# A change to a kernel

A Trainium2 kernel in raw Bass. Each change is traced through the code before it is run; then its result is given, and at the end why.

## The inputs

From the reference program:

~~~python
kernel_name = 'mk_decoder_preln_d1_seqx_r4_e7ee21'
~~~

The reference program's inputs, by name, type and shape:

~~~text
x: float32 [4, 1024, 256]
ctx_1024: float32 [4, 77, 256]
mask_BxSxS2_ik0: int32 [4, 1024, 77]
L0_attn_qkv_w: float32 [768, 256]
L0_attn_qkv_b: float32 [768]
L0_attn_out_w: float32 [256, 256]
L0_attn_out_b: float32 [256]
L0_xattn_Wq: float32 [256, 256]
L0_xattn_bq: float32 [256]
L0_xattn_Wk: float32 [256, 256]
L0_xattn_bk: float32 [256]
L0_xattn_Wv: float32 [256, 256]
L0_xattn_bv: float32 [256]
L0_xattn_Wo: float32 [256, 256]
L0_xattn_bo: float32 [256]
L0_ffn_index_b: int32 [512]
L0_ffn_index_t: int32 [512]
L0_ffn_sw1: float32 [128, 256]
L0_ffn_sb1: float32 [128]
L0_ffn_sw2: float32 [128, 256]
L0_ffn_sb2: float32 [128]
L0_ffn_sw3: float32 [256, 128]
L0_ffn_sb3: float32 [256]
L0_ffn_s_ln_g: float32 [128]
L0_ffn_s_ln_b: float32 [128]
L0_ffn_sg_w: float32 [1, 256]
L0_ffn_sg_b: float32 [1]
L0_ffn_eg_w: float32 [8, 256]
L0_ffn_eg_b: float32 [8]
L0_ffn_exp_bias: float32 [8]
L0_ffn_ew1: float32 [8, 128, 256]
L0_ffn_eb1: float32 [8, 128]
L0_ffn_ew2: float32 [8, 128, 256]
L0_ffn_eb2: float32 [8, 128]
L0_ffn_ew3: float32 [8, 256, 128]
L0_ffn_eb3: float32 [8, 256]
L0_ffn_sel_ln_g: float32 [128]
L0_ffn_sel_ln_b: float32 [128]
~~~

## The kernel

This version passes the check below. Parts that the changes do not touch are left out, as marked.

~~~python
from collections import namedtuple
from contextlib import ExitStack
import concourse.bass as bass
from concourse import mybir
F32 = mybir.dt.float32
BF16 = mybir.dt.bfloat16
I32 = mybir.dt.int32
U32 = mybir.dt.uint32
ALU = mybir.AluOpType
ACT = mybir.ActivationFunctionType
P = 128
NB, S, D = 4, 1024, 256
TPB = S // P
NT = NB * TPB
CH = D // P
NH, HD = 16, 16
HC = NH // CH
HV = HD + 1
RG = 4
KX = 77
HF = 128
NE = 8
MT = 512 // P
EPS = 1e-6
LN_EPS = 1e-5
FAR = 3e38
LOW = 1e30
XSCALE = 1.0 / 16.0
GT = 4
NG = NT // GT
GW = GT * P
AHEAD = 8
BLOCKS = (2, 3, 0, 1)
NS = NT + 5
NBLK = MT + NE - 1
NMG = -(-NBLK // GT)
LAST = NG + NMG - 1
def wait(eng, sem, value):
    if value > 0:
        eng.wait_ge(sem, value)
def decoder_block(nc, A):
    ctx = ExitStack()
    with ctx:
        def sb(name, shape, dt=F32):
            return ctx.enter_context(nc.sbuf_tensor(name, shape, dt))
        def sem(name):
            return ctx.enter_context(nc.semaphore(name))
        ident = sb("ident", [P, P])
        ident16 = sb("ident16", [P, P], BF16)
        causal = sb("causal", [P, P])
# ... lines 51 to 109 left out
        vp = sb("vp", [P, 3, NH // 2, 96])
        k_tok = sb("k_tok", [P, 2, D])
        state = sb("state", [P, 3, CH, 2, HD])
        rden_t = sb("rden_t", [P, 2, D])
        s_t = sb("s_t", [P, RG, 4, P])
# ... lines 115 to 124 left out
        def kt(slot, ch):
            return arena[:, slot, ch * GW:(ch + 1) * GW]
        def qall(slot, ch):
            return arena[:, slot, (CH + ch) * GW:(CH + ch + 1) * GW]
        def qpar(slot, ch, par):
            k = 2 * CH + 2 * ch + par
            return arena[:, slot, k * GW:(k + 1) * GW]
        def qpair(slot, ch):
            k = 2 * CH + 2 * ch
            return arena[:, slot, k * GW:(k + 2) * GW].rearrange("p (s n) -> p s n", s=2)
        def ksum(slot, ch):
            return arena[:, 2, (CH * slot + ch) * GW:(CH * slot + ch + 1) * GW]
        def qkc(slot, ch):
            k = 2 * CH + CH * slot + ch
            return arena[:, 2, k * GW:(k + 1) * GW]
# ... lines 140 to 212 left out
        sbank = [ctx.enter_context(nc.psum_tensor(f"sbank{i}", [P, 512], F32)) for i in range(RG)]
        bank = [ctx.enter_context(nc.psum_tensor(f"bank{i}", [P, 512], F32)) for i in range(4)]
# ... lines 215 to 269 left out
        def tok(t):
            return slice((t % GT) * P, (t % GT + 1) * P)
        def starts(t):
            return t % TPB == 0
        def is_tile(t):
            return 0 <= t < NT
        def is_group(n):
            return 0 <= n < NG
        def is_moe(n):
            return NG <= n <= LAST
        def blocks_of(k):
            return range(GT * k, min(GT * k + GT, NBLK))
        def updates(t):
            return t - t // TPB
        @block.sync
        def _(sp):
            def load(dst, src, done):
                sp.dma_start(dst, src).then_inc(done, 16)
            def wide(name, n=P):
                return A[name].partition_broadcast(n)
            def chunks(name):
                return A[name].rearrange("(c p) n -> p c n", p=P)
# ... lines 292 to 322 left out
            for t in range(NT):
                sp.wait_ge(x2_ready, t + 1)
                sp.dma_start(rows_v[t], x[:, t, :]).then_inc(rows_stored[t // GT], 16)
            def store_out(g):
                sp.wait_ge(out_ready, GT * (g + 1))
                sp.dma_start(out_v[g], x[:, g * GT:(g + 1) * GT, :]).then_inc(out_stored, 16)
# ... lines 329 to 343 left out
        def _(pe):
            def transpose(dst, src):
                return pe.transpose(dst, src, ident[:, :])
            def tr_h1(t, dst):
                wait(pe, h1_ready, t + 1)
                for ch in range(CH):
                    mm = transpose(dst[:, ch * P:(ch + 1) * P], h1[:, t % 2, ch * P:(ch + 1) * P])
                mm.then_inc(t1_done, 1)
            def qk_block(g, blk, dst):
                wait(pe, h1t_ready, GT * (g + 1))
                cb = BLOCKS[blk]
                for ch in range(CH):
                    mm = pe.matmul(dst[:, :], w_qkv[:, ch, cb * P:(cb + 1) * P], h1t[:, g % 3, ch, :],
                                   start=(ch == 0), stop=(ch == CH - 1))
                mm.then_inc(qk_done, 1)
            def values(t):
                wait(pe, h1t_ready, t + 1)
                for ch in range(CH):
                    mm = pe.matmul(bank[0][:, 0:D], h1t[:, (t // GT) % 3, ch, tok(t)], w_qkv[:, ch, 2 * D:3 * D],
                                   start=(ch == 0), stop=(ch == CH - 1))
                mm.then_inc(v_done, 1)
            def scores(t):
                slot = (t // GT) % 2
                wait(pe, qk_ready, 4 * (t // GT) + 2)
                wait(pe, qpar_ready, 4 * (t // GT + 1))
                wait(pe, s_masked, 2 * t)
                wait(pe, s_copied, 2 * t)
                for ch in range(CH):
                    for r in range(RG):
                        rows = slice(32 * r, 32 * r + 32)
                        both = sbank[r][:, 2 * ch * P:2 * (ch + 1) * P].rearrange("p (s n) -> p s n", s=2)
                        mm = pe.matmul(both, kt(slot, ch)[rows, tok(t)], qpair(slot, ch)[rows, :, tok(t)],
                                       start=True, stop=True)
                mm.then_inc(s_done, 1)
            def from_state(t):
                slot = (t // GT) % 2
                wait(pe, h1t_ready, min(t + 1 + AHEAD + 1, NT))
                wait(pe, x2_ready, t - 2)
                wait(pe, state_ready, 2 * updates(t - 1) + 2)
                for ch in range(CH):
                    for r in range(RG):
                        rows = slice(32 * r, 32 * r + 32)
                        pe.matmul(bank[3][rows, ch * P:(ch + 1) * P],
                                  state[rows, (t - 1) % 3, ch, :, :].rearrange("p s e -> p (s e)"),
                                  qall(slot, ch)[rows, tok(t)], start=(ch == 0), stop=False, skip_group_check=True)
            def numerators(t):
                wait(pe, h1t_ready, min(t + 1 + AHEAD + 1, NT))
                wait(pe, x2_ready, t - 2)
                first = starts(t)
                wait(pe, s_masked, 2 * t + 2)
                wait(pe, s_pooled, 2 * t + 2)
                wait(pe, v_ready, t + 1)
                for ch in range(CH):
                    for par in range(2):
                        for r in range(RG):
                            head = HC * ch + 2 * r + par
                            v_of = vp[:, t % 3, head // 2, 32 * par:32 * par + 32]
                            mm = pe.matmul(bank[3][32 * r:32 * r + 32, ch * P:(ch + 1) * P], v_of,
                                           s_t[:, r, 2 * ch + par, :], start=(first and ch + par == 0),
                                           stop=(ch + par == 2), skip_group_check=True)
                mm.then_inc(num_done, 1)
            def step(pe, i):
                K, M, B, F, V = i, i - 1, i - 3, i + AHEAD, i + 1
                g = i // GT + 1
                if is_tile(M):
                    scores(M)
                if is_tile(B):
                    wait(pe, h2_ready, B + 1)
                    wait(pe, pt_ready, B)
                    for ch in range(CH):
                        mm = transpose(bank[1][:, ch * P:(ch + 1) * P], h2[:, B % 2, ch * P:(ch + 1) * P])
                    mm.then_inc(t2_done, 1)
                if is_tile(F):
                    wait(pe, x2_ready, i - 3)
                    tr_h1(F, bank[3])
                if g < NG:
                    wait(pe, x1_ready, i - 1)
                    wait(pe, v_ready, i + 1)
                    qk_block(g, i % GT, bank[0])
                if is_tile(K):
                    wait(pe, qk_ready, 4 * (K // GT) + 2)
                    if is_tile(B):
                        wait(pe, h2t_ready, B + 1)
                    for ch in range(CH):
                        mm = transpose(bank[1][:, ch * P:(ch + 1) * P], kt((K // GT) % 2, ch)[:, tok(K)])
                    mm.then_inc(ktr_done, 1)
                if is_tile(K):
                    wait(pe, qkc_ready, 2 * (K // GT) + 2)
                    wait(pe, den_ready, K)
                    wait(pe, state_ready, 2 * updates(K))
                    for ch in range(CH):
                        mm = pe.matmul(bank[2][:, ch * P:(ch + 1) * P], same_head[:, :], qkc((K // GT) % 2, ch)[:, tok(K)],
                                       start=True, stop=True, skip_group_check=True)
                    mm.then_inc(den_done, 1)
                if is_tile(M) and not starts(M):
                    from_state(M)
                if is_tile(V):
                    wait(pe, qk_ready, min(4 * NG, 4 * g + i % GT + 1))
                    wait(pe, x1_ready, i - 1)
                    values(V)
                if is_tile(K) and (K + 1) % TPB:
                    wait(pe, ktok_ready, K + 1)
                    wait(pe, den_ready, K + 1)
                    wait(pe, v_ready, K + 1)
                    for ch in range(CH):
                        for r in range(RG):
                            col = D + ch * 2 * HD
                            v_of = vp[:, K % 3, RG * ch + r, :].rearrange("p (s e) -> p s e", s=2)[:, :, 0:HD]
                            mm = pe.matmul(bank[2][32 * r:32 * r + 32, col:col + 2 * HD],
                                           k_tok[:, K % 2, ch * P + 32 * r:ch * P + 32 * r + 32], v_of,
                                           start=True, stop=True, skip_group_check=True)
                    mm.then_inc(st_done, 1)
                if is_tile(B):
                    if is_tile(K):
                        wait(pe, ktok_ready, K + 1)
                    wait(pe, h2t_ready, B + 1)
                    off = (B // TPB) * KX
                    for ch in range(CH):
                        mm = pe.matmul(bank[1][:, 0:KX], h2t[:, B % 2, ch, :], w_score[:, ch, off:off + KX],
                                       start=(ch == 0), stop=(ch == CH - 1))
                    mm.then_inc(sc_done, 1)
                if is_tile(M):
                    numerators(M)
                if i >= NT:
                    to_features(pe, i - NT)
                    gate_products(pe, i - NT - 1)
                if is_tile(B):
                    wait(pe, exp_done, B + 1)
                    transpose(bank[1][0:KX, 0:P], prob[:, B % 2, :]).then_inc(ptr_done, 1)
                if is_tile(M):
                    wait(pe, attn_ready, M + 1)
                    if is_tile(V):
                        wait(pe, v_ready, V + 1)
                    for ch in range(CH):
                        mm = pe.matmul(bank[0][:, 0:D], attn_t[:, M % 2, ch, :], w_out[:, ch, :],
                                       start=(ch == 0), stop=(ch == CH - 1))
                    mm.then_inc(out_done, 1)
                if is_tile(B):
                    wait(pe, pt_ready, B + 1)
                    if is_tile(M):
                        wait(pe, attn_ready, M + 1)
                    pe.matmul(bank[3][:, 0:D], prob_t[:, B % 2, :], w_value[0:KX, B // TPB, :], start=True, stop=True)\
                        .then_inc(px_done, 1)
                if i >= NT:
                    y_products(pe, i - NT - 2)
            def prep(pe):
                pe.wait_ge(w_x_in, 16 * 7)
                pe.wait_ge(qk_ready, 4)
                for n, (w, out) in enumerate(((w_xk, 0), (w_xv, 2))):
                    for fo in range(CH):
                        for ec in range(CH):
                            mm = pe.matmul(sbank[out + fo][:, 0:NB * KX], w[:, ec, fo * P:(fo + 1) * P],
                                           ctx_t[:, ec, :], start=(ec == 0), stop=(ec == CH - 1))
                        mm.then_inc(prep_pe, 1)
# ... lines 498 to 521 left out
                pe.matmul(sbank[1][:, D:2 * D], mean128[:, :], w_3c[:, :], start=False, stop=True,
                          skip_group_check=True).then_inc(prep_pe, 1)
            def to_features(pe, n):
                if is_group(n):
                    wait(pe, s_masked, 2 * NT)
                    wait(pe, s_copied, 2 * NT)
                    wait(pe, h3_ready, 2 * (n + 1))
                    wait(pe, h3_pooled, 2 * (n + 1))
                    wait(pe, h3t_ready, 2 * n)
                    for ch in range(CH):
                        for j in range(GT):
                            mm = transpose(sbank[ch][:, j * P:(j + 1) * P], h3[:, j, ch * P:(ch + 1) * P])
                    mm.then_inc(t3_done, 1)
                elif is_moe(n):
                    wait(pe, h3t_ready, 2 * n)
                    pe.wait_ge(hs_loaded[n - NG], 16)
                    for ch in range(CH):
                        for j, b in enumerate(blocks_of(n - NG)):
                            mm = transpose(sbank[ch][:, j * P:(j + 1) * P], hs_in[:, b, ch * P:(ch + 1) * P])
                    mm.then_inc(t3_done, 1)
            def gate_products(pe, n, expert=None):
                if is_group(n):
                    wait(pe, h3t_ready, 2 * (n + 1))
                    wait(pe, th_ready, n)
                    wait(pe, z_ready, n)
                    for blk in range(2):
                        for ch in range(CH):
                            mm = pe.matmul(sbank[2 + blk][:, :], w_12[:, ch, blk * HF:(blk + 1) * HF], h3t[:, n % 2, ch, :],
                                           start=(ch == 0), stop=(ch == CH - 1))
                        mm.then_inc((x1_done, x12_done)[blk], 1)
                elif is_moe(n):
                    k = n - NG
                    wait(pe, h3t_ready, 2 * (n + 1))
                    wait(pe, th_ready, NG)
                    wait(pe, z_ready, NG)
                    wait(pe, mz_ready, 2 * k)
                    for j, b in enumerate(blocks_of(k)):
                        dst = sbank[2 + j // 2][:, (j % 2) * D:(j % 2 + 1) * D]
                        for ch in range(CH):
                            w = we_12[:, bass.ds(expert[b], 1), ch, :].rearrange("p o n -> p (o n)")
                            pe.matmul(dst, h3t[:, n % 2, ch, j * P:(j + 1) * P], w, start=(ch == 0), stop=False)
                        mm = pe.matmul(dst, block_hot[:, b:b + 1].to_broadcast([NE, P]), be_12[:, :], start=False, stop=True)
                        if j == 1:
                            mm.then_inc(mxa_done, 1)
                    mm.then_inc(x12_done, 1)
            def z_features(pe, n):
                if is_moe(n):
                    k = n - NG
                    wait(pe, mz_ready, 2 * (k + 1))
                    wait(pe, zmv_ready, NT)
                    wait(pe, mzt_ready, k)
                    for j, b in enumerate(blocks_of(k)):
                        mm = transpose(bank[0][:, j * P:(j + 1) * P], m_z[:, j, :])
                    mm.then_inc(mztr_done, 1)
            def y_products(pe, n, expert=None):
                if is_group(n):
                    wait(pe, x1_ready, NT)
                    wait(pe, den_ready, NT)
                    wait(pe, pt_ready, NT)
                    wait(pe, z_ready, n + 1)
# ... lines 582 to 600 left out
            def expert_bias(pe):
                pe.wait_ge(w_moe_in, 16 * 9)
                pe.wait_ge(cols_ready, 2)
                wait(pe, x2_ready, NT)
                for e in range(NE):
                    mm = pe.matmul(bank[3][0:NE, 0:D], lnb_cols[:, e, :], we_3[:, e, :], start=(e == 0),
                                   stop=(e == NE - 1))
                mm.then_inc(be3_pe, 1)
            def expert_means(pe, part):
                wait(pe, be3_ready, 1)
                wait(pe, w3e_ready, part)
                pe.matmul(bank[3][:, :], g_wide[:, :], we_3[:, 2 * part:2 * part + 2, :], start=True, stop=True)\
                    .then_inc(wmean_pe, 1)
            def route_features(pe, half):
                wait(pe, w3e_ready, 4)
                wait(pe, hg_ready, 2 * half + 2)
                wait(pe, hgt_ready, half)
                for j in range(2):
                    for ch in range(CH):
                        mm = transpose(bank[3][:, (2 * j + ch) * P:(2 * j + ch + 1) * P],
                                       hg[:, 2 * half + j, ch * P:(ch + 1) * P])
                mm.then_inc(hgt_pe, 1)
            def route_logits(pe):
                pe.wait_ge(hgt_ready, 2)
                for m in range(MT):
                    for ch in range(CH):
                        mm = pe.matmul(bank[3][:, m * 16:m * 16 + NE + 1], hgt[:, m, ch, :], w_gate[:, ch, :],
                                       start=(ch == 0), stop=(ch == CH - 1))
                mm.then_inc(logit_pe, 1)
# ... lines 630 to 642 left out
            def onehot_features(pe):
                pe.wait_ge(rank_read, 1)
                for m in range(MT):
                    mm = transpose(bank[3][0:NE, m * P:(m + 1) * P], onehot[:, m, :])
                mm.then_inc(oht_pe, 1)
            def gathered_bias(pe, half):
                pe.wait_ge(oht_ready, 1)
                wait(pe, ga_ready, 2 * half)
                for j in range(2):
                    mm = pe.matmul(bank[3][:, j * D:(j + 1) * D], onehot_t[:, 2 * half + j, :], be_3[:, :],
                                   start=True, stop=True)
                mm.then_inc(gbe_done, 1)
# ... lines 655 to 710 left out
        def _(act):
            def copy(dst, src):
                return act.activation(dst, src, ACT.Copy)
            def flat(t):
                return t.rearrange("p c n -> p (c n)")
            def norm_h1(t, mean_rstd, rstd):
                wait(act, t1_done, t - 1)
                act.activation(h1[:, t % 2, :], x[:, t, :], ACT.Identity, bias=mean_rstd, scale=rstd)\
                    .then_inc(h1_ready, 1)
            def evict_h1(t, src):
                wait(act, t1_done, t + 1)
                copy(h1t[:, (t // GT) % 3, :, tok(t)], src[:, 0:D].rearrange("p (c n) -> p c n", c=CH))\
                    .then_inc(h1t_ready, 1)
            def parities(g, ch):
                for par in range(2):
                    wait(act, qk_ready, 4 * g + 3 + ch)
                    wait(act, s_done, GT * (g - 1))
                    act.activation(qpar(g % 2, ch, par), qall(g % 2, ch), ACT.Identity, scale=parity[:, par:par + 1])\
                        .then_inc(qpar_ready, 1)
            def step(act, i):
                K, M, B, F = i, i - 1, i - 3, i + AHEAD
                g, blk = i // GT + 1, i % GT
                if is_tile(F):
                    if i == 0:
                        act.wait_ge(first_chain, 16)
                        norm_h1(F, nr_first[:, AHEAD:AHEAD + 1], r_first[:, AHEAD:AHEAD + 1])
                    else:
                        wait(act, nr_ready, i)
                        norm_h1(F, nr[:, i - 1, 0:1], rr[:, i - 1, 0:1])
                if is_tile(M):
                    for r in range(2):
                        wait(act, s_done, M + 1)
                        wait(act, num_done, M)
                        copy(flat(s_t[:, r, :, :]), sbank[r][:, :]).then_inc(s_copied, 1)
                if is_tile(B):
                    wait(act, t2_done, B + 1)
                    wait(act, sc_done, B - 1)
                    copy(flat(h2t[:, B % 2]), bank[1][:, 0:D]).then_inc(h2t_ready, 1)
                if i >= NT:
                    evict_features(i - NT)
                if is_tile(F):
                    evict_h1(F, bank[3])
                if is_tile(K):
                    wait(act, ktr_done, K + 1)
                    wait(act, st_done, updates(K - 1))
                    copy(k_tok[:, K % 2, :], bank[1][:, 0:D]).then_inc(ktok_ready, 1)
                if g < NG and blk >= 2:
                    parities(g, blk - 2)
                if is_tile(B):
                    wait(act, nmx_ready, B + 1)
                    wait(act, ptr_done, B - 1)
                    wait(act, rsum_done, B - 1)
                    act.activation(prob[:, B % 2, :], sc[:, B % 2, :], ACT.Exp, bias=nmx[:, B % 2:B % 2 + 1], scale=XSCALE,
                                   accum_out=psum_[:, B % 2:B % 2 + 1]).then_inc(exp_done, 1)
                    wait(act, ptr_done, B + 1)
                    wait(act, px_done, B - 1)
                    copy(prob_t[:, B % 2, :], bank[1][0:KX, 0:P]).then_inc(pt_ready, 1)
                if i == NT - 2:
                    norm_h3(0)
                if i >= NT:
                    norm_h3(i - NT + 1)
                    gates(i - NT - 1)
            def prep(act):
# ... lines 774 to 779 left out
                for eo in range(CH):
                    act.wait_ge(prep_pe, 5 + eo)
                    copy(w_score[:, eo, :], sbank[eo][:, 0:NB * KX]).then_inc(prep_act, 1)
                act.wait_ge(prep_pe, 7)
                copy(c_score[:, :], sbank[2][:, 0:NB * KX]).then_inc(prep_act, 1)
            def norm_h3(G):
                if not is_group(G):
                    return
                for j in range(2):
                    t = GT * G + j
                    s = t + 4
                    wait(act, nr_ready, s + 1)
                    wait(act, v_done, NT - GT)
                    wait(act, t3_done, G)
                    wait(act, x2_ready, t + 1)
                    act.activation(h3[:, j, :], x[:, t, :], ACT.Identity, bias=nr[:, s, 2:3], scale=rr[:, s, 2:3])\
                        .then_inc(h3_ready, 1)
            def evict_features(n):
                if is_group(n) or is_moe(n):
                    size = P * (GT if is_group(n) else len(blocks_of(n - NG)))
                    for ch in range(CH):
                        wait(act, t3_done, n + 1)
                        wait(act, x12_done, n - 1)
                        copy(h3t[:, n % 2, ch, 0:size], sbank[ch][:, 0:size]).then_inc(h3t_ready, 1)
            def gates(n):
                if is_group(n):
                    wait(act, x1_done, n + 1)
                    wait(act, u_ready, n)
                    act.activation(hx, sbank[2][:, :], ACT.Identity, bias=hb_1[:, 0:1], scale=0.5).then_inc(hx_ready, 1)
                    wait(act, z_ready, n)
                    act.wait_ge(hx_ready, n + 1)
# ... lines 811 to 823 left out
            def evict_z(n):
                if is_moe(n):
                    k = n - NG
                    size = P * len(blocks_of(k))
                    wait(act, mztr_done, k + 1)
                    wait(act, y_done, GT * (n - 1))
                    copy(z_t[:, n % 2, 0:size], bank[0][:, 0:size]).then_inc(mzt_ready, 1)
            def evict_routed(half):
                act.wait_ge(hgt_pe, half + 1)
                copy(hgt[:, 2 * half:2 * half + 2, :, :].rearrange("p m c n -> p (m c n)"), bank[3][:, :])\
                    .then_inc(hgt_ready, 1)
            act.dma_start(ident[:, :], A["ident"]).then_inc(ident_in, 16)
            act.dma_start(w_qkv[:, :, :], A["w_qkv"].rearrange("(c p) n -> p c n", p=P)).then_inc(w_qkv_in, 16)
            act.dma_start(causal[:, :], A["causal"]).then_inc(consts_in, 16)
            act.dma_start(parity[:, :], A["parity"]).then_inc(consts_in, 16)
            act.dma_start(own_wide[:, :], A["own_head"]).then_inc(consts_in, 16)
# ... lines 840 to 874 left out
        def _(dve):
            def heads(t):
                return t.rearrange("p (a s e) -> p a s e", s=2, e=HD)
            def qk_evict(n, src):
                g, blk = n // 4, n % 4
                wait(dve, qk_done, n + 1)
                wait(dve, s_done, GT * (g - 1))
                wait(dve, num_done, GT * (g - 2))
                cb = BLOCKS[blk]
                dst = kt(g % 2, blk) if blk < 2 else qall(g % 2, blk - 2)
                dve.tensor_scalar(dst, src[:, :], b_qk[:, cb:cb + 1], EPS, ALU.add, ALU.max).then_inc(qk_ready, 1)
            def v_evict(t):
                wait(dve, v_done, t + 1)
                wait(dve, num_done, t - 2)
                v_of = vp[:, t % 3].rearrange("p a (s e) -> p a s e", s=2)[:, :, :, 0:HD]
                dve.tensor_tensor(v_of, heads(bank[0][:, 0:D]), heads(b_v[:, :]), ALU.add).then_inc(v_ready, 1)
            def sum_keys(g, ch):
                wait(dve, qk_ready, 4 * g + ch + 1)
                wait(dve, ksum_ready, 2 * g + ch - 1)
                wait(dve, qkc_ready, 2 * g - 2)
                before = 0.0 if g % 2 == 0 else ksum((g - 1) % 2, ch)[:, GW - 1:GW]
                dve.tensor_tensor_scan(ksum(g % 2, ch), kt(g % 2, ch), zero1[:, 0:1].to_broadcast([P, GW]), before,
                                       ALU.add, ALU.add).then_inc(ksum_ready, 1)
            def by_queries(g, ch):
                wait(dve, qk_ready, 4 * g + 3 + ch)
                wait(dve, ksum_ready, 2 * g + ch + 1)
                wait(dve, den_done, GT * (g - 1))
                dve.tensor_tensor(qkc(g % 2, ch), ksum(g % 2, ch), qall(g % 2, ch), ALU.mult).then_inc(qkc_ready, 1)
            def new_state(t):
                u = updates(t)
                wait(dve, st_done, u + 1)
                wait(dve, num_done, t - 2)
                wait(dve, state_ready, 2 * u)
                added = bank[2][:, D:D + CH * 2 * HD].rearrange("p (c s e) -> p c s e", c=CH, s=2)
                for par in range(2):
                    own = parity[:, par:par + 1]
                    now = state[:, t % 3, :, par, :]
                    if starts(t):
                        dve.tensor_scalar(now, added[:, :, par, :], own, None, ALU.mult).then_inc(state_ready, 1)
                    else:
                        dve.scalar_tensor_tensor(out=now, in0=added[:, :, par, :], scalar=own,
                                                 in1=state[:, (t - 1) % 3, :, par, :], op0=ALU.mult, op1=ALU.add)\
                            .then_inc(state_ready, 1)
            def step(dve, i):
                K, M, X1, B, X2, V, L = i, i - 1, i - 2, i - 3, i - 4, i + 1, i + AHEAD + 1
                g = i // GT + 1
                if is_tile(X1):
                    wait(dve, out_done, X1 + 1)
                    wait(dve, x_biased, X1 + 1)
                    dve.tensor_tensor(x[:, X1, :], bank[0][:, 0:D], x[:, X1, :], ALU.add).then_inc(x1_ready, 1)
                norms = []
                if is_tile(L):
                    norms.append((0, L))
                if is_tile(X1):
                    norms.append((1, X1))
                if is_tile(X2):
                    norms.append((2, X2))
                    wait(dve, px_done, X2 + 1)
                    wait(dve, rsum_done, X2 + 1)
                    dve.scalar_tensor_tensor(out=x[:, X2, :], in0=bank[3][:, 0:D], scalar=rsum[:, X2 % 2:X2 % 2 + 1],
                                             in1=x[:, X2, :], op0=ALU.mult, op1=ALU.add).then_inc(x2_ready, 1)
                if is_tile(M):
                    for r in range(2, RG):
                        wait(dve, s_done, M + 1)
                        wait(dve, num_done, M)
                        dve.tensor_tensor(s_t[:, r, :, :], sbank[r][:, :].rearrange("p (s q) -> p s q", s=4),
                                          causal[:, :].unsqueeze(1).to_broadcast([P, 4, P]), ALU.mult)\
                            .then_inc(s_masked, 1)
                for k, t in norms:
                    if k == 0:
                        wait(dve, x_in[t // GT], 16)
                    elif k == 1:
                        wait(dve, x1_ready, t + 1)
                    else:
                        wait(dve, x2_ready, t + 1)
                    wait(dve, mv_ready, i)
                    last = dve.bn_stats(stats[:, k, :], x[:, t, :])
                if norms:
                    last.then_inc(stat_done, 1)
                    wait(dve, stat_done, i + 1)
                    for k, t in norms:
                        last = dve.bn_aggr(mv[:, i, k, :], stats[:, k, :])
                    last.then_inc(mv_ready, 1)
                if i % GT == 0 and i // GT < NG:
                    G = i // GT
                    wait(dve, xbias_ready, G - 1)
                    wait(dve, max_done, GT * (G - 1))
                    dve.tensor_scalar(xbias[:, G % 2, :, :], xmask[:, GT * G:GT * (G + 1), :], 0, -FAR,
                                      ALU.is_equal, ALU.mult).then_inc(xmask_ready, 1)
                if g < NG:
                    qk_evict(4 * g + i % GT, bank[0])
                if is_tile(K):
                    wait(dve, den_done, K + 1)
                    wait(dve, attn_ready, K - 1)
                    dve.reciprocal(rden_t[:, K % 2, :], bank[2][:, 0:D]).then_inc(den_ready, 1)
                if is_tile(V):
                    v_evict(V)
                if is_tile(B):
                    dve.wait_ge(init_pool, 1)
                    dve.wait_ge(sc_done, B + 1)
                    wait(dve, exp_done, B - 1)
                    dve.wait_ge(xbias_ready, B // GT + 1)
                    dve.tensor_tensor_reduce(sc[:, B % 2, :], bank[1][:, 0:KX], xbias[:, (B // GT) % 2, B % GT, :], 1.0, -LOW,
                                             ALU.add, ALU.max, mx[:, B % 2:B % 2 + 1]).then_inc(max_done, 1)
                if is_tile(K) and (K + 1) % TPB:
                    new_state(K)
                if is_tile(B):
                    wait(dve, max_done, B + 1)
                    dve.tensor_scalar(nmx[:, B % 2:B % 2 + 1], mx[:, B % 2:B % 2 + 1], -XSCALE, None, ALU.mult)\
                        .then_inc(nmx_ready, 1)
                if is_tile(M):
                    wait(dve, num_done, M + 1)
                    wait(dve, den_ready, M + 1)
                    wait(dve, out_done, M - 1)
                    dve.scalar_tensor_tensor(out=attn_t[:, M % 2, :, :].rearrange("p c n -> p (c n)"),
                                             in0=rden_t[:, M % 2, :], scalar=1.0 / EPS, in1=bank[3][:, 0:D],
                                             op0=ALU.min, op1=ALU.mult).then_inc(attn_ready, 1)
                if is_tile(B):
                    wait(dve, exp_done, B + 1)
                    dve.reciprocal(rsum[:, B % 2:B % 2 + 1], psum_[:, B % 2:B % 2 + 1]).then_inc(rsum_done, 1)
                if i >= NT:
                    if i == NT + 1:
                        expert_constants()
                    at(i - NT - 1)
                if g < NG:
                    if i % GT in (1, 2):
                        sum_keys(g, i % GT - 1)
                    if i % GT == 3:
                        for ch in range(CH):
                            by_queries(g, ch)
            def prep(dve):
                dve.wait_ge(w_x_in, 16 * 7)
                dve.tensor_copy(bq_wide[:, :, :], b_xqkv[:, 0, :].unsqueeze(2).to_broadcast([P, CH, P]))\
                    .then_inc(prep_dve, 1)
                dve.wait_ge(w_ffn_in, 16 * 7)
                dve.tensor_copy(lnb_wide[:, :], ln_b[:, 0:1].to_broadcast([P, P])).then_inc(prep_dve, 1)
                dve.tensor_scalar(hb_1[:, :], b_12[:, 0:1], 0.5, None, ALU.mult)
                dve.tensor_scalar(w_3c[:, :], w_3[:, :], ln_g[:, 0:1], None, ALU.mult).then_inc(prep_dve, 1)
# ... lines 1013 to 1019 left out
                dve.tensor_tensor(y_bias[:, :], sbank[1][:, 0:D], b_3[:, :], ALU.add)
                dve.tensor_tensor(w_3c[:, :], w_3c[:, :], sbank[1][:, D:2 * D], ALU.subtract).then_inc(prep_dve, 1)
            def y_evict(n):
                if is_group(n):
# ... lines 1024 to 1031 left out
                elif is_moe(n):
                    k = n - NG
                    for j, b in enumerate(blocks_of(k)):
                        wait(dve, y_done, min(NT + b + 2 - b % 2, NT + NBLK))
                        wait(dve, mr_ready, k + 1)
                        dve.tensor_scalar(ys[:, b, :], bank[1 + j // 2][:, (j % 2) * D:(j % 2 + 1) * D],
# ... lines 1038 to 1081 left out
            def at(q):
                y_evict(q - 2)
                gated(q)
                z_variance(q - 1)
            def expert_constants():
                dve.wait_ge(w_moe_in, 16 * 9)
                dve.scalar_tensor_tensor(out=idx_f[:, :], in0=idx_b[:, :], scalar=float(S), in1=idx_t[:, :],
                                         op0=ALU.mult, op1=ALU.add).then_inc(idx_ready, 1)
                dve.tensor_copy(lnb_cols[:, :, :].rearrange("p a b -> p (a b)")[:, 0:NE * NE:NE + 1],
                                ln_b[:, 1:2].to_broadcast([P, NE])).then_inc(cols_ready, 1)
                dve.tensor_scalar(g_wide[:, :], ln_g[:, 1:2].to_broadcast([P, P]), 1.0 / HF, None, ALU.mult)\
                    .then_inc(cols_ready, 1)
                dve.tensor_copy(causal16[:, :], causal[:, :]).then_inc(cols_ready, 1)
                dve.tensor_tensor_scan(iota12[:, :], zero1[:, 0:1].to_broadcast([P, 12]),
                                       one1[:, 0:1].to_broadcast([P, 12]), -1.0, ALU.add, ALU.add).then_inc(cols_ready, 1)
                dve.wait_ge(idx_ready, 1)
                dve.tensor_copy(idx_u[:, :], idx_f[:, :]).then_inc(idx_ready, 1)
                dve.wait_ge(cols_ready, 4)
                dve.tensor_scalar(iota128[:, :], iota12[:, 0:MT], float(P), None, ALU.mult).then_inc(cols_ready, 1)
            def expert_bias():
                dve.wait_ge(be3_pe, 1)
                dve.tensor_tensor(be_3[:, :], bank[3][0:NE, 0:D], be_3[:, :], ALU.add).then_inc(be3_ready, 1)
            def expert_weights(part):
                dve.wait_ge(wmean_pe, part + 1)
                own = we_3[:, 2 * part:2 * part + 2, :].rearrange("p e n -> p (e n)")
                dve.scalar_tensor_tensor(out=own, in0=own, scalar=ln_g[:, 1:2], in1=bank[3][:, :],
                                         op0=ALU.mult, op1=ALU.subtract).then_inc(w3e_ready, 1)
            def gathered_stats():
                dve.wait_ge(gathered, 16 * MT)
                for m in range(MT):
                    dve.bn_stats(g_stats[:, m, :], g_x2[:, m, :]).then_inc(g_stat, 1)
                for m in range(MT):
                    dve.wait_ge(g_stat, m + 1)
                    dve.bn_aggr(g_mv[:, m, :], g_stats[:, m, :]).then_inc(g_agg, 1)
            def add_gate_bias():
                dve.wait_ge(logit_pe, 1)
                logits = bank[3][:, 0:MT * 16].rearrange("p (m n) -> p m n", m=MT)[:, :, 0:NE + 1]
                dve.tensor_tensor(logit[:, :, :], logits, b_gate[:, :].unsqueeze(1).to_broadcast([P, MT, NE + 1]),
                                  ALU.add).then_inc(logit_ready, 1)
            links = [0]
            def then_wait(ins):
                links[0] += 1
                ins.then_inc(gate_chain, 1)
                dve.wait_ge(gate_chain, links[0])
            def choose_experts():
                dve.wait_ge(elog_done, 1)
                then_wait(dve.tensor_scalar(e_log1[:, :, :], e_log[:, :, :], 1.0, None, ALU.add))
                then_wait(dve.reciprocal(score[:, :, :], e_log1[:, :, :]))
                then_wait(dve.tensor_tensor(pick[:, :, :], score[:, :, 0:NE],
                                            b_pick[:, :].unsqueeze(1).to_broadcast([P, MT, NE]), ALU.add))
# ... lines 1132 to 1137 left out
                then_wait(dve.tensor_copy(best_f[:, :], best_i[:, :, 0]))
                then_wait(dve.tensor_tensor(onehot[:, :, :], iota8[:, :].unsqueeze(1).to_broadcast([P, MT, NE]),
                                            best_f[:, :].unsqueeze(2).to_broadcast([P, MT, NE]), ALU.is_equal))
                dve.tensor_copy(onehot16[:, :, :], onehot[:, :, :]).then_inc(onehot_ready, 1)
            def choose_slots():
                dve.wait_ge(rank_pe, 1)
                ranks = bank[3][:, 0:MT * NE].rearrange("p (m e) -> p m e", m=MT)
                total = bank[3][:, MT * NE:(MT + 1) * NE]
                then_wait(dve.tensor_tensor(over[:, :, :], total.unsqueeze(2).to_broadcast([P, NE, MT]),
                                            iota128[:, :].unsqueeze(1).to_broadcast([P, NE, MT]), ALU.is_gt))
                then_wait(dve.tensor_reduce(blocks[:, :], over[:, :, :], mybir.AxisListType.X, ALU.add))
                then_wait(dve.tensor_tensor_scan(end_block[:, :], blocks[:, :], zero1[:, 0:1].to_broadcast([P, NE]), 0.0,
                                                 ALU.add, ALU.add))
                then_wait(dve.tensor_tensor(base[:, :], end_block[:, :], blocks[:, :], ALU.subtract))
# ... lines 1152 to 1159 left out
                dve.tensor_scalar(slot_y[:, :], slot_f[:, :], float(NBLK * P), None, ALU.add).then_inc(slot_ready, 1)
                then_wait(dve.tensor_tensor(past[:, :, :], iota12[:, 0:NBLK].unsqueeze(2).to_broadcast([P, NBLK, NE]),
                                            end_block[:, :].unsqueeze(1).to_broadcast([P, NBLK, NE]), ALU.is_ge))
                then_wait(dve.tensor_reduce(block_e[:, 0:NBLK], past[:, :, :], mybir.AxisListType.X, ALU.add))
                then_wait(dve.tensor_scalar(block_e[:, 0:NBLK], block_e[:, 0:NBLK], float(NE - 1), None, ALU.min))
                then_wait(dve.tensor_copy(block_i[:, 0:NBLK], block_e[:, 0:NBLK]))
                then_wait(dve.tensor_tensor(block_oh[:, :, :], iota8[0:NE, :].unsqueeze(1).to_broadcast([NE, NBLK, NE]),
# ... lines 1167 to 1171 left out
            def weigh():
                then_wait(dve.tensor_tensor(oh_score[:, :, :], onehot[:, :, :], score[:, :, 0:NE], ALU.mult))
                then_wait(dve.tensor_copy(pair[:, :, 0], score[:, :, NE]))
                then_wait(dve.tensor_reduce(pair[:, :, 1], oh_score[:, :, :], mybir.AxisListType.X, ALU.add))
                then_wait(dve.tensor_reduce(pair_max[:, :], pair[:, :, :], mybir.AxisListType.X, ALU.max))
                dve.tensor_tensor(pair_d[:, :, :], pair[:, :, :], pair_max[:, :].unsqueeze(2).to_broadcast([P, MT, 2]),
                                  ALU.subtract).then_inc(pair_ready, 1)
# ... lines 1179 to 1188 left out
            def add_expert_bias(half):
                dve.wait_ge(gbe_done, half + 1)
                for j in range(2):
                    m = 2 * half + j
                    dve.scalar_tensor_tensor(out=g_a[:, m, :], in0=bank[3][:, j * D:(j + 1) * D], scalar=mix[:, m, 1:2],
                                             in1=g_a[:, m, :], op0=ALU.mult, op1=ALU.add).then_inc(ga_ready, 1)
            def add_shared(m):
                dve.wait_ge(gathered_out, 16 * MT)
                dve.wait_ge(ga_ready, m + 1)
                dve.scalar_tensor_tensor(out=g_a[:, m, :], in0=g_of[:, m, :], scalar=mix[:, m, 0:1], in1=g_a[:, m, :],
                                         op0=ALU.mult, op1=ALU.add).then_inc(gb_ready, 1)
            def add_expert(m):
                dve.wait_ge(gathered_ys[m], 16)
                dve.wait_ge(gb_ready, m + 1)
                dve.scalar_tensor_tensor(out=g_out[:, m, :], in0=g_ys[:, m, :], scalar=mix[:, m, 1:2], in1=g_a[:, m, :],
                                         op0=ALU.mult, op1=ALU.add).then_inc(gout_ready, 1)
            def first_stats_of(lo, hi):
                for t in range(lo, hi):
                    dve.wait_ge(x_in[t // GT] if t >= GT else x_first[t // 2], 16)
                    dve.bn_stats(first_stats[:, t, :], x[:, t, :]).then_inc(first_stat, 1)
                for t in range(lo, hi):
                    dve.wait_ge(first_stat, t + 1)
                    dve.bn_aggr(mv_first[:, t, :], first_stats[:, t, :]).then_inc(mv_first_ready, 1)
# ... lines 1212 to 1272 left out
        def _(pool):
# ... lines 1274 to 1288 left out
            def step(pool, i):
                K, M, X1, X2, L = i, i - 1, i - 2, i - 4, i + AHEAD + 1
                if is_tile(M):
                    for r in range(2):
                        wait(pool, s_copied, 2 * M + r + 1)
                        pool.tensor_tensor(s_t[:, r, :, :], s_t[:, r, :, :],
                                           causal[:, :].unsqueeze(1).to_broadcast([P, 4, P]), ALU.mult)\
                            .then_inc(s_pooled, 1)
                if is_tile(X1) or is_tile(L) or is_tile(X2):
                    wait(pool, mv_ready, i + 1)
                    pool.tensor_scalar(ve[:, i, :], mv[:, i, :, 1], LN_EPS, 1.0, ALU.add, ALU.mult).then_inc(ve_ready, 1)
                    pool.tensor_scalar(nm[:, i, :], mv[:, i, :, 0], -1.0, 1.0, ALU.mult, ALU.mult).then_inc(ve_ready, 1)
                    pool.wait_ge(ve_ready, 2 * i + 2)
                    pool.tensor_tensor(rr[:, i, :], ve[:, i, :], neg_half[:, 0:3], ALU.pow).then_inc(rr_ready, 1)
                    pool.wait_ge(rr_ready, i + 1)
                    pool.tensor_tensor(nr[:, i, :], nm[:, i, :], rr[:, i, :], ALU.mult).then_inc(nr_ready, 1)
                if is_tile(X1):
                    wait(pool, t2_done, X1 - 1)
                    wait(pool, x1_ready, X1 + 1)
                    pool.tensor_scalar(h2[:, X1 % 2, :], x[:, X1, :], nm[:, i, 1:2], rr[:, i, 1:2], ALU.add, ALU.mult)\
                        .then_inc(h2_ready, 1)
                if is_tile(K):
                    wait(pool, h1_ready, K + 1)
                    pool.tensor_tensor(x[:, K, :], x[:, K, :], b_out[:, :], ALU.add).then_inc(x_biased, 1)
                if i % GT == 0 and i // GT < NG:
                    G = i // GT
                    if G == 0:
                        pool.wait_ge(prep_act, 7)
                    wait(pool, xmask_ready, G + 1)
                    off = (GT * G // TPB) * KX
                    pool.tensor_tensor(xbias[:, G % 2, :, :], xbias[:, G % 2, :, :],
                                       c_score[:, off:off + KX].unsqueeze(1).to_broadcast([P, GT, KX]), ALU.add)\
                        .then_inc(xbias_ready, 1)
# ... lines 1322 to 1333 left out
            def at(q):
# ... lines 1335 to 1342 left out
                if is_group(q - 1):
                    G = q - 1
# ... lines 1345 to 1359 left out
            def gather(m, dst, src, index, done):
                pool.indirect_dma_start(out=dst[:, m, :], out_offset=None, in_=src,
                                        in_offset=bass.IndirectOffsetOnAxis(index[:, m:m + 1], 0)).then_inc(done, 16)
# ... lines 1363 to 1424 left out
def kernel(**inputs):
# ... lines 1426 to 1431 left out
    both = lambda n, axis=1: np.concatenate([a[n + "1"], a[n + "2"]], axis=axis)
    arrays = {
# ... lines 1434 to 1466 left out
        "iota8": np.tile(np.arange(NE, dtype=np.float32), (P, 1)),
# ... lines 1468 to 1470 left out
    A = {k: nc.dram_tensor(f"in_{k}", v.shape, mybir.dt.from_np(v.dtype), kind="ExternalInput").ap()
         for k, v in arrays.items()}
    A["rows"] = nc.dram_tensor("rows", (NB * S, 2 * D), F32, kind="Internal").ap()
    A["out"] = nc.dram_tensor("out_0", (NB * S, D), F32, kind="ExternalOutput").ap()
# ... lines 1475 to 1478 left out
~~~

## The check

Each version is built for the chip and then run in the instruction-level simulator with its race detector on. The run must end, and the outputs must be finite and agree with the reference within bounds. A version can fail by a data race, a semaphore race, a deadlock, NaN or inf, wrong values, a read of memory that it has not written, or a refusal by the build. The simulator fills memory that was never written with NaN and refuses most reads of bytes that still belong to an earlier tile.

## Change 1, to the kernel above

~~~diff
--- before.py
+++ after.py
@@ -413,9 +413,6 @@
                     for ch in range(CH):
                         mm = transpose(bank[1][:, ch * P:(ch + 1) * P], h2[:, B % 2, ch * P:(ch + 1) * P])
                     mm.then_inc(t2_done, 1)
-                if is_tile(F):
-                    wait(pe, x2_ready, i - 3)
-                    tr_h1(F, bank[3])
                 if g < NG:
                     wait(pe, x1_ready, i - 1)
                     wait(pe, v_ready, i + 1)
@@ -427,32 +424,23 @@
                     for ch in range(CH):
                         mm = transpose(bank[1][:, ch * P:(ch + 1) * P], kt((K // GT) % 2, ch)[:, tok(K)])
                     mm.then_inc(ktr_done, 1)
+                if is_tile(F):
+                    wait(pe, x2_ready, i - 3)
+                    wait(pe, state_ready, 2 * updates(K))
+                    tr_h1(F, bank[3])
                 if is_tile(K):
                     wait(pe, qkc_ready, 2 * (K // GT) + 2)
                     wait(pe, den_ready, K)
-                    wait(pe, state_ready, 2 * updates(K))
                     for ch in range(CH):
                         mm = pe.matmul(bank[2][:, ch * P:(ch + 1) * P], same_head[:, :], qkc((K // GT) % 2, ch)[:, tok(K)],
                                        start=True, stop=True, skip_group_check=True)
                     mm.then_inc(den_done, 1)
-                if is_tile(M) and not starts(M):
-                    from_state(M)
                 if is_tile(V):
                     wait(pe, qk_ready, min(4 * NG, 4 * g + i % GT + 1))
                     wait(pe, x1_ready, i - 1)
                     values(V)
-                if is_tile(K) and (K + 1) % TPB:
-                    wait(pe, ktok_ready, K + 1)
-                    wait(pe, den_ready, K + 1)
-                    wait(pe, v_ready, K + 1)
-                    for ch in range(CH):
-                        for r in range(RG):
-                            col = D + ch * 2 * HD
-                            v_of = vp[:, K % 3, RG * ch + r, :].rearrange("p (s e) -> p s e", s=2)[:, :, 0:HD]
-                            mm = pe.matmul(bank[2][32 * r:32 * r + 32, col:col + 2 * HD],
-                                           k_tok[:, K % 2, ch * P + 32 * r:ch * P + 32 * r + 32], v_of,
-                                           start=True, stop=True, skip_group_check=True)
-                    mm.then_inc(st_done, 1)
+                if is_tile(M) and not starts(M):
+                    from_state(M)
                 if is_tile(B):
                     if is_tile(K):
                         wait(pe, ktok_ready, K + 1)
@@ -464,6 +452,19 @@
                     mm.then_inc(sc_done, 1)
                 if is_tile(M):
                     numerators(M)
+                if is_tile(K) and (K + 1) % TPB:
+                    wait(pe, ktok_ready, K + 1)
+                    wait(pe, x2_ready, i - 3)
+                    wait(pe, h1t_ready, min(i + AHEAD + 1, NT))
+                    wait(pe, v_ready, K + 1)
+                    for ch in range(CH):
+                        for r in range(RG):
+                            col = D + ch * 2 * HD
+                            v_of = vp[:, K % 3, RG * ch + r, :].rearrange("p (s e) -> p s e", s=2)[:, :, 0:HD]
+                            mm = pe.matmul(bank[3][32 * r:32 * r + 32, col:col + 2 * HD],
+                                           k_tok[:, K % 2, ch * P + 32 * r:ch * P + 32 * r + 32], v_of,
+                                           start=True, stop=True, skip_group_check=True)
+                    mm.then_inc(st_done, 1)
                 if i >= NT:
                     to_features(pe, i - NT)
                     gate_products(pe, i - NT - 1)
@@ -482,6 +483,8 @@
                     wait(pe, pt_ready, B + 1)
                     if is_tile(M):
                         wait(pe, attn_ready, M + 1)
+                    if is_tile(K):
+                        wait(pe, state_ready, 2 * updates(K + 1))
                     pe.matmul(bank[3][:, 0:D], prob_t[:, B % 2, :], w_value[0:KX, B // TPB, :], start=True, stop=True)\
                         .then_inc(px_done, 1)
                 if i >= NT:
@@ -905,7 +908,7 @@
                 wait(dve, st_done, u + 1)
                 wait(dve, num_done, t - 2)
                 wait(dve, state_ready, 2 * u)
-                added = bank[2][:, D:D + CH * 2 * HD].rearrange("p (c s e) -> p c s e", c=CH, s=2)
+                added = bank[3][:, D:D + CH * 2 * HD].rearrange("p (c s e) -> p c s e", c=CH, s=2)
                 for par in range(2):
                     own = parity[:, par:par + 1]
                     now = state[:, t % 3, :, par, :]
@@ -963,10 +966,6 @@
                                       ALU.is_equal, ALU.mult).then_inc(xmask_ready, 1)
                 if g < NG:
                     qk_evict(4 * g + i % GT, bank[0])
-                if is_tile(K):
-                    wait(dve, den_done, K + 1)
-                    wait(dve, attn_ready, K - 1)
-                    dve.reciprocal(rden_t[:, K % 2, :], bank[2][:, 0:D]).then_inc(den_ready, 1)
                 if is_tile(V):
                     v_evict(V)
                 if is_tile(B):
@@ -976,8 +975,6 @@
                     dve.wait_ge(xbias_ready, B // GT + 1)
                     dve.tensor_tensor_reduce(sc[:, B % 2, :], bank[1][:, 0:KX], xbias[:, (B // GT) % 2, B % GT, :], 1.0, -LOW,
                                              ALU.add, ALU.max, mx[:, B % 2:B % 2 + 1]).then_inc(max_done, 1)
-                if is_tile(K) and (K + 1) % TPB:
-                    new_state(K)
                 if is_tile(B):
                     wait(dve, max_done, B + 1)
                     dve.tensor_scalar(nmx[:, B % 2:B % 2 + 1], mx[:, B % 2:B % 2 + 1], -XSCALE, None, ALU.mult)\
@@ -989,9 +986,15 @@
                     dve.scalar_tensor_tensor(out=attn_t[:, M % 2, :, :].rearrange("p c n -> p (c n)"),
                                              in0=rden_t[:, M % 2, :], scalar=1.0 / EPS, in1=bank[3][:, 0:D],
                                              op0=ALU.min, op1=ALU.mult).then_inc(attn_ready, 1)
+                if is_tile(K) and (K + 1) % TPB:
+                    new_state(K)
                 if is_tile(B):
                     wait(dve, exp_done, B + 1)
                     dve.reciprocal(rsum[:, B % 2:B % 2 + 1], psum_[:, B % 2:B % 2 + 1]).then_inc(rsum_done, 1)
+                if is_tile(K):
+                    wait(dve, den_done, K + 1)
+                    wait(dve, attn_ready, K - 1)
+                    dve.reciprocal(rden_t[:, K % 2, :], bank[2][:, 0:D]).then_inc(den_ready, 1)
                 if i >= NT:
                     if i == NT + 1:
                         expert_constants()
~~~

### Trace

1. The hunks, in order:
- PE `tr_h1(F, bank[3])` moves after the key transpose and gains `state_ready >= 2 * updates(K)`.
- The denominator products lose that wait, and `from_state(M)` moves after `values(V)`.
- State products move from bank[2] to bank[3], columns 256 to 319, after `numerators(M)`. They wait for `ktok_ready`, `x2_ready`, `h1t_ready` and `v_ready`; `den_ready` goes.
- The px product gains `state_ready >= 2 * updates(K + 1)`.
- DVE `new_state` reads bank[3] and follows the `attn_t` write. The `rden_t` reciprocal moves near the step's end.

2. Can the new waits close a cycle? At i=0, PE needs state_ready 0, then issues den 0, values 1 and state product 0. DVE evicts qk and v, waits st_done 1, raises state_ready to 2 and then takes the reciprocal for den_ready 1. PE has already posted st_done and den_done, so neither blocks.

3. At i=10, `tr_h1(18)` needs x2_ready 7 and state_ready 2*updates(10)=18. Tiles 0 to 9 without tile 7 give 9 updates, hence 18, all from DVE steps up to 9. Denominator 10 needs den_ready 10, from DVE step 9. DVE then reaches `attn_t` 9 with den_ready 10 already met, and new_state(10) after st_done 10. The px product needs 2*updates(11)=20, which new_state(10) supplies. No cycle appears.

4. Boundaries: K=7 makes no update, and px asks 2*updates(8)=14, supplied by tiles 0 to 6. K=31 asks 2*updates(32)=56, the total of 28 updates. At i=32 K is no tile, so that wait disappears; the last state was consumed earlier. Counts agree.

5. Is ACT held by the moved transpose? `evict_h1(F)` follows the h2t copy, while the key transpose before `tr_h1` waits for h2t_ready B+1. That copy needs only t2_done B+1 and an earlier sc_done, both issued ahead. ACT then evicts h1 and copies k_tok, so `h1t_ready` and `ktok_ready` arrive.

6. Does state data survive in bank[3]? The next transpose waits for the previous state's read. When F ends, px of the prior step has waited for the state read before the next from_state. Bank[2] no longer carries the state products, and den_ready K orders PE's next denominators after DVE's read.

7. Does `start=True` in columns 256 to 319 damage numerators? The PSUM page of the Trainium skill says it clears written bits over the bank and the written quadrants, not data. `numerators(M)` has finished accumulating when these later matmuls execute on PE. Two ch writes use columns 256 to 287 and 288 to 319 and neither accumulates. Values hold. Operands remain SBUF inputs and a PSUM output; DVE `scalar_tensor_tensor` has one PSUM tensor, the other in SBUF.

8. Who else touches bank[3] between numerators and state products? At i=1, PE writes numerators of tile 0, with `mm.then_inc(num_done, 1)` giving 1. DVE needs `num_done, M + 1` = 1, `den_ready, M + 1` = 1 and out_done 0, then reads `in1=bank[3][:, 0:D]` over all partitions.

9. Does any state-product wait follow that read? At i=1 they are ktok_ready 2 (ACT), x2_ready -2 (none), h1t_ready 10 (ACT) and v_ready 2. DVE raises v_ready 2 before or at step 0's `v_evict(1)`, ahead of `attn_t` 0. None implies attn_ready 1. PE can therefore write `bank[3][32 * r:32 * r + 32, 256:288]` while DVE reads columns 0 to 255 of the same bank and quadrants.

10. Does a reverse edge help? `new_state` follows the attention read, but its st_done wait orders only itself after PE. `attn_ready` is awaited by PE only later, at out and px. The middle trip i=10 has the same gap: x2_ready 7, h1t_ready 19, v_ready 11, none tied to attn_ready 10. At K=31 there is no state product.

11. Do disjoint columns excuse this? The skill's PSUM page says a TensorE write and a VectorE read on one bank and quadrant collide even at disjoint columns, and asks for ordering by bank and quadrant. The old placement waited `den_ready, K + 1`, separating PE from the bank[2] read; the new one names no attention read.

12. Forecast: progress and values hold under the traced counts, with no new unwritten read. The unordered access recurs from i=1: state products against the `attn_t` read in bank[3]. A PSUM bank conflict should be reported first. The remaining doubt is whether the detector treats disjoint columns as one bank.

Verdict before the run: it fails with a data race (chance of passing: 12 in 100).

### Result

The version failed with a data race.

~~~text
PsumBankConflict: PSUM bank conflict (core 0): DVE READ(bank3) and the earlier PE WRITE(bank3) both use PSUM bank 7, partitions 0-31, and nothing orders them: the earlier instruction is PE instruction #107 and engine DVE is only synchronized with PE instructions through #102.
Prior Instruction I-353 :  PE Matmult out=[dt.float32@bank3_set+288:[[512, 32], [1, 32]]] in=[dt.float32@vp_set+1152:[[2304, 128], [48, 2], [1, 16]], dt.float32@k_tok_set+384:[[512, 128], [1, 32]]] start_tensor_calc=True stop_tensor_calc=True tile_size=(128, 32) tile_position=(0, 0) 
Current Instruction I-5123 : DVE TensorScalarPtr wait:S[dve_den]>=1 out=[dt.float32@attn_t_set:[[512, 128], [1, 256]]] in=[dt.float32@rden_t_set:[[512, 128], [1, 256]], 1000000, dt.float32@bank3_set:[[512, 128], [1, 256]]] op0=AluOpType.min reverse0=False op1=AluOpType.mult reverse1=False apply_transpose=False is_tensor_scalar_addr=False is_scalar_tensor_tensor=True is_tensor_tensor_scan=False negate_second_output=False  update:S[dve_attn]++1
~~~

## Trying a fix

Step 9 found this. I-353 writes bank3_set+288, the ch=1 state product of K=1; I-5123 is the attention read of tile 0, slot 0, and PE #107 is beyond DVE's synchronization at #102. State products need `attn_ready` K, which equals M + 1, before their first bank[3] write.

~~~diff
--- before.py
+++ after.py
@@ -457,4 +457,5 @@
                     wait(pe, x2_ready, i - 3)
                     wait(pe, h1t_ready, min(i + AHEAD + 1, NT))
+                    wait(pe, attn_ready, K)
                     wait(pe, v_ready, K + 1)
                     for ch in range(CH):
~~~

The attention read of tile M then completes before the state products write the bank. The read needs numerators already issued and `den_ready` from the previous step, so no cycle arises; `new_state` follows it on DVE. Later writers are covered by `state_ready` at px and at `tr_h1`, and the h1 and px reads by the kept waits. At i=0 the wait is zero and drops out. The remaining risk lies in the left-out lines and the moved reciprocal. Chance of passing: 90 in 100.

The patched version passed the check.

The run confirms that `attn_ready` K orders the state products after the `attn_t` read and that no cycle follows under this check; the patched version was not run on a chip. The patch cures the fault. It gives up the overlap of these products with that read and keeps the moves of the change. Placing the state products behind the out product, which already waits `attn_ready, M + 1`, is another place, not run.

## Why change 1 failed

The deciding rule is exclusion by bank and quadrant, not by address. It comes from the PSUM page of the Trainium skill, which measured TensorE writes colliding with VectorE reads even at disjoint columns, so a chip would be harmed if the two overlap in time (not run there). Before the change, PE's next bank[3] write after the attention read was px, or the next trip's `tr_h1`, and both came after PE had waited `attn_ready, M + 1`.

The trace in hindsight. Steps 8 to 11 decided it. Step 8 contains one false value, "out_done 0": at i=1, M=0, so `wait(dve, out_done, M - 1)` asks -1 and is skipped; the finding is unaffected. The counts of step 3 and step 4 recompute: `state_ready` 18 and 20 at i=10, 56 at K=31. The first result settles step 12's doubt: columns 288 to 319 against 0 to 255 of one bank are reported as a conflict. The pass of the patched version agrees with the forecast that progress and values hold. The verdict rested on printed lines.

To carry over. When a matmul result is moved into a PSUM bank that another engine reads or writes, check that a semaphore wait, or a chain of them, orders the new write against each such access of the same bank and quadrant, even at disjoint columns. A done count raised before the new matmul does not cover it.
